# Graph neural network with edge attention, gated update and convolution layers

A Trainium2 kernel in raw Bass, and a series of changes to it. Each change is traced through the code, then its result is given.

The kernel sorts the edges into tiles of 128 and keeps one record per edge in DRAM tables, with node features, weights and one-hot selectors in SBUF. Five programs, `pool`, `sp`, `act`, `pe` and `dve`, run side by side: DVE builds one-hot matrices and scores, PE turns and multiplies them into PSUM banks, act copies results out, and SP and pool move records and messages. Loops over `T` edge tiles and `NB` node blocks are written as stages with leads, so that one engine prepares a tile while another uses an earlier one. Large buffers such as `Q`, `S`, `G` and `acc` are reused through views from phase to phase. Named semaphores with running counts order every hand-over between the engines and the DMA queues.

## The inputs

The reference program's inputs, by name, type and shape:

~~~text
x: float32 [3125, 256]
src: int32 [53125]
dst: int32 [53125]
edge_attr_8: float32 [53125, 8]
edge_type_16: int32 [53125]
edge_weight: float32 [53125]
L0_gnn_W: float32 [256, 256]
L0_gnn_b: float32 [256]
L1_gnn_Wq: float32 [256, 256]
L1_gnn_Wk: float32 [256, 256]
L1_gnn_Wv: float32 [256, 256]
L1_gnn_Wo: float32 [256, 256]
L2_gnn_relvectors: float32 [16, 256]
L2_gnn_w_ih: float32 [768, 256]
L2_gnn_w_hh: float32 [768, 256]
L2_gnn_b_ih: float32 [768]
L2_gnn_b_hh: float32 [768]
L3_gnn_W1: float32 [256, 128]
L3_gnn_b1: float32 [128]
L3_gnn_W2: float32 [128, 64]
L3_gnn_b2: float32 [64]
L3_gnn_fc1_w: float32 [64, 128]
L3_gnn_fc1_b: float32 [128]
L3_gnn_fc2_w: float32 [128, 256]
L3_gnn_fc2_b: float32 [256]
~~~

## The kernel

This version passes the check below. Parts that the changes do not touch are left out, as marked.

~~~python
from contextlib import ExitStack
import concourse.bass as bass
from concourse import mybir
F32 = mybir.dt.float32
I32 = mybir.dt.int32
BF16 = mybir.dt.bfloat16
F16 = mybir.dt.float16
ALU = mybir.AluOpType
ACT = mybir.ActivationFunctionType
AX = mybir.AxisListType
ET = mybir.EngineType
P = 128
EPS = 1e-5
BIG = float(2**100)
RECW = 13
R_SRC, R_DST, R_TYPE, R_W, R_POS, R_BIAS = 0, 1, 2, 3, 4, 5
U = 8
GR = 16
PR = 4
WIN = 4
AHEAD = WIN * U
GRP = 16
GT = 5
GW = GT * P
GH = GW // 2
CH = 64
CUT = 3 * P
SLOTS = 4
NA = 6
class Link:
    def __init__(self, eng, sem, done=0, turn=None, per_turn=0):
        self.eng, self.sem, self.done, self.turn, self.per_turn, self.n = eng, sem, done, turn, per_turn, 0
    def __call__(self, ins):
        self.n += 1
        ins.then_inc(self.sem, 1)
# ... lines 36 to 39 left out
    def put(self, ins):
        self.n += 1
        ins.then_inc(self.sem, 1)
    def join(self):
        self.eng.wait_ge(self.sem, self.done + self.n)
    def end(self):
        assert self.turn is None or self.n == self.per_turn, (self.n, self.per_turn)
class Step:
    def __init__(self, base, off):
        self.base, self.off = base, off
    def __mul__(self, k):
        return Step(self.base * k, self.off * k)
    def __add__(self, k):
        return self.base + (self.off + k)
    def __sub__(self, k):
        return self + -k
def ds(start, n):
    return bass.ds(start.base + start.off if isinstance(start, Step) else start, n)
def column(ap, t, width=1, first=0, n=1):
    if isinstance(t, int):
        return ap[:, t * width + first:t * width + first + n]
    return ap[:, t.off * width + first:][:, bass.ds(t.base * width, n)]
# ... lines 62 to 64 left out
    def peeled(begin, end):
        for t in range(begin, end):
            for lead, stage in stages:
                if 0 <= t + lead < steps:
                    stage(t + lead, (t + lead) % size, (t + lead) // size)
# ... lines 70 to 76 left out
def piped(steps, *stages, size=2):
    for t in range(-max(lead for lead, _ in stages), steps):
        for lead, stage in stages:
            if 0 <= t + lead < steps:
                stage(t + lead, (t + lead) % size, (t + lead) // size)
def gnn_kernel(nc, x, src, dst, edge_attr, edge_type, edge_weight, w0, b0, wq, wk, wv, wo, rel,
               w_ih, w_hh, b_ih, b_hh, w1, b1, w2, b2, fc1_w, fc1_b, fc2_w, fc2_b, out, debug=None):
    N, D = x.shape
    E, H = edge_attr.shape
    NREL = rel.shape[0]
    D1, D2, DF = w1.shape[1], w2.shape[1], fc1_w.shape[1]
    DH = D // H
    NB = -(-N // P)
    NLAST = N - (NB - 1) * P
    EC = E // P
    EREST = E - EC * P
    T = -(-(-(-E // P) + NB - 1) // GRP) * GRP
    TURNS = T // U
    NG = NB // GT
    NK = NB * NG
# ... lines 97 to 100 left out
    SCALE = float(DH) ** 0.5
    assert D == 256 and H * GRP == P and EREST < P
    tab_rec = nc.dram_tensor("tab_rec", (E + P, RECW), I32, kind="Internal").ap()
    MW = D + 2
    tab_m = nc.dram_tensor("tab_m", (E + P, MW), F32, kind="Internal").ap()
    tab_k = nc.dram_tensor("tab_k", (NB * P, D), F32, kind="Internal").ap()
    tab_v = nc.dram_tensor("tab_v", (NB * P, D), F32, kind="Internal").ap()
    tab_c = nc.dram_tensor("tab_c", (NK, 1), F32, kind="Internal").ap()
    tab_A = nc.dram_tensor("tab_A", (NG, NB, P, GW), F32, kind="Internal").ap()
    with ExitStack() as ctx:
        def sb(name, shape, dt=F32):
            return ctx.enter_context(nc.sbuf_tensor(name, shape, dt))
        def sem(name):
            return ctx.enter_context(nc.semaphore(name))
        X = sb("X", [P, NB * D])
        ACCW = D + H + NREL
        acc = sb("acc", [P, NB * ACCW])
        Q = sb("Q", [P, NB * D])
        S = sb("S", [P, T * H])
# ... lines 120 to 123 left out
        NWT = 10 + 2 * (3 * D // P)
        WT = sb("WT", [P, 2, NWT * P])
        W1 = sb("W1", [P, 2, D1])
        W2 = sb("W2", [P, D2])
        FC1 = sb("FC1", [D2, DF])
        FC2 = sb("FC2", [P, D])
        REL = sb("REL", [NREL, D])
        BO = {"ih": 0, "hh": 0, "b0": 0, "fc2": D, "fc1": 2 * D, "b1": 2 * D + DF, "b2": 0}
        BP = {"ih": 0, "hh": 1, "b0": 2, "fc2": 2, "fc1": 2, "b1": 2, "b2": 3}
        assert 2 * D + DF + D1 == 3 * D
        brow = sb("brow", [4, 3 * D])
        pick = sb("pick", [4, 4 * P])
        bcols = sb("bcols", [P, 3])
        wnat = Q[:, 0:NWT * D].rearrange("p (r n) -> p r n", n=D)
        G = sb("G", [P, GR, D + NREL])
        Gf = G[:, :, :].rearrange("p r n -> p (r n)")
        AB = Gf[:, 0:NA * GW].rearrange("p (r n) -> p r n", n=GW)
        BH = (EC + 1) // 2
        b_ohs = Gf[:, D + NREL:].bitcast(BF16)[:, 0:BH * NB].rearrange("p (t s) -> p t s", s=NB)
        b_ohg = Gf[:, D + NREL:].bitcast(BF16)[:, BH * NB:BH * (NB + NG)].rearrange("p (t g) -> p t g", g=NG)
        assert 2 * BH == EC + 1 and BH * (NB + NG) <= 2 * (GR - 1) * (D + NREL)
        oh = sb("oh", [P, U, P])
        ohT = sb("ohT", [P, 4, P])
        WW = D + H + NREL
        workf = sb("work", [P, 4 * WW])
        work = workf[:, :].rearrange("p (s n) -> p s n", s=4)
        srci = sb("srci", [P, T + U], I32)
        posi = sb("posi", [P, T + U], I32)
        gru = sb("gru", [P, 4 * D])
        prod = gru[:, :].rearrange("p (s n) -> p s n", s=4)
        small_t = gru[:, 0:T]
        sg_row = gru[0:1, T:2 * T]
        epsb = sb("epsb", [P, 1])
        ident = sb("ident", [P, P])
        ones = sb("ones", [P, P])
        iota_i = workf[:, 0:512].bitcast(I32)
        iota_f = sb("iota_f", [P, 512])
# ... lines 161 to 184 left out
        A = sb("A", [P, D])
        AT = sb("AT", [P, 2, P])
        XS = sb("XS", [P, D])
        XT = sb("XT", [P, 2, P])
        Y = sb("Y", [P, D])
        KV = sb("KV", [P, 2 * D])
        off = sb("off", [P, 4, 4])
        XT2 = oh[:, 0:2, :]
        TG = work[:, 1, 0:D]
        RT = acc[:, 0:2 * NB * P].rearrange("p (c n) -> p c n", c=2)
# ... lines 195 to 198 left out
        DB = S[:, 0:NB * P]
        W12 = KV[0:D2, 0:D]
        BB = KV[:, D:2 * D]
        FCT = A[:, 0:D2]
        FCB = A[:, P:2 * P]
# ... lines 204 to 214 left out
        GROUPS = T // GRP
# ... lines 216 to 219 left out
        DTW = P + 2
        MAXW = GROUPS * DTW // 2
        def turned_nodes(of, g):
            return of[:, 0:MAXW].bitcast(F16)[:, g * DTW:(g + 1) * DTW]
        def maxima(of, g):
            return of[:, MAXW + g * P:MAXW + (g + 1) * P]
        assert MAXW + GROUPS * P <= NB * D
        flags = dT
        AW = H + NREL
# ... lines 229 to 233 left out
        carry = workf[0:H, 0:2 * T].rearrange("p (a t) -> p a t", a=2)
        apart, broken = KV[0:H, 0:T], ohT[:, :, :].rearrange("p r n -> p (r n)")[0:H, 0:T]
        way = acc[0:H, tail + 2 * T:tail + 3 * T]
        assert tail + 2 * T <= NB * D and tail + 3 * T <= NB * ACCW and 2 * T <= 4 * WW and T <= 4 * P
        shares = gru[:, 0:2 * GRP * AW].rearrange("p (s t c) -> p s t c", s=2, t=GRP)
        padr = sb("padr", [P, RECW], I32)
        rest = acc[:, (EC + 1) * RECW:]
        recs = acc[:, 0:(EC + 1) * RECW].bitcast(I32).rearrange("p (t c) -> p t c", c=RECW)
        recsf = acc[:, 0:(EC + 1) * RECW].rearrange("p (t c) -> p t c", c=RECW)
        in_src = S[:, 0:EC + 1].bitcast(I32)
        in_dst = S[:, EC + 1:2 * (EC + 1)].bitcast(I32)
        in_typ = S[:, 2 * (EC + 1):3 * (EC + 1)].bitcast(I32)
        in_w = S[:, 3 * (EC + 1):4 * (EC + 1)]
        in_att = rec[:, 0:(EC + 1) * H].bitcast(F32)
        junk = S[:, 4 * (EC + 1):5 * (EC + 1)]
        tile_of = S[:, 5 * (EC + 1):6 * (EC + 1)]
        pos = S[:, 6 * (EC + 1):7 * (EC + 1)]
        run_to = rest[:, 0:EC + 1]
        in_it = rest[:, EC + 1:2 * (EC + 1)].bitcast(I32)
        ones_t = rest[:, 2 * (EC + 1):3 * (EC + 1)]
        PSA = ctx.enter_context(nc.psum_tensor("PSA", [P, 8 * 512], F32))
        PS = [PSA[:, 512 * i:512 * (i + 1)] for i in range(8)]
        kf = S[0:1, 0:T2]
        kk = S[:, T2:2 * T2].bitcast(I32)
        sk = S[:, 2 * T2:3 * T2].bitcast(I32)
        ohd = S[:, 3 * T2:3 * T2 + 4 * GW // 2].bitcast(BF16).rearrange("p (r n) -> p r n", n=GW)
        o2 = 3 * T2 + 4 * GW // 2
        ohs = S[:, o2:o2 + U * P // 2].bitcast(BF16).rearrange("p (r n) -> p r n", n=P)
        assert o2 + U * P // 2 <= T * H
        iota_h = gru[:, 0:GW // 2].bitcast(F16)
        iota_w = gru[:, GW // 2:GW // 2 + GW].bitcast(I32)
        def pairs(t):
            if isinstance(t, int) and t >= 512:
                return WT[:, 1, 2 * (t - 512):2 * (t - 512) + 2]
            return column(WT[:, 0, 0:1024], t, 2, 0, 2)
        block_sems = {}
        def s_(name):
            if name not in block_sems:
                block_sems[name] = sem(name)
            return block_sems[name]
# ... lines 274 to 284 left out
        def rows(ap, n):
            return ap.rearrange("(a n) -> a n", a=1)
# ... lines 287 to 295 left out
        NORMS = ["n1", "n2", "n3"]
        ROWS = [sem(f"rows{u}") for u in range(GR)]
# ... lines 298 to 311 left out
        def wait_old(eng, sem_, count):
            if not isinstance(count, int) or count > 0:
                eng.wait_ge(sem_, count + 0)
        def settle(eng):
            eng.sem_inc(passed, 1)
        def loaded(eng, row, t, most):
            _, values = nc.values_load_multi_w_load_instructions(column(row, t, 1, 0, U), engines=[eng],
                                                                 bass_reorder=False)
            return [v.with_bounds(min_val=0, max_val=most) for v in values]
        @block.gpsimd
        def _(pool):
            pool.memset(ident[:, :], 0.0).then_inc(blank, 1)
            pool.memset(tri[:, :], 1.0).then_inc(blank, 1)
            pool.memset(triP[:, :], 1.0).then_inc(blank, 1)
            pool.memset(pick[:, :], 0.0).then_inc(blank, 1)
            pool.memset(ones[:, :], 1.0).then_inc(consts, 1)
            pool.iota(iota_i, [[1, 512]], base=0, channel_multiplier=0).then_inc(blank, 1)
            pool.wait_ge(blank, 5)
            pool.affine_select(out=ident[:, :], in_=ident[:, :], compare_op=ALU.not_equal, fill=1.0, base=0,
                               pattern=[[-1, P]], channel_multiplier=1).then_inc(consts, 1)
            pool.affine_select(out=tri[:, :], in_=tri[:, :], compare_op=ALU.is_ge, fill=0.0, base=0,
                               pattern=[[1, NB]], channel_multiplier=-1).then_inc(consts, 1)
            pool.tensor_copy(iota_f[:, :], iota_i).then_inc(consts, 1)
            pool.affine_select(out=pick[:, :], in_=pick[:, :], compare_op=ALU.not_equal, fill=1.0, base=0,
                               pattern=[[-1, 4], [0, P]], channel_multiplier=1).then_inc(consts, 1)
            pool.affine_select(out=triP[:, :], in_=triP[:, :], compare_op=ALU.is_gt, fill=0.0, base=0,
                               pattern=[[1, P]], channel_multiplier=-1).then_inc(consts, 1)
            for t in range(T):
                if t % CH == 0:
                    pool.wait_ge(s_("places"), t // CH + 1)
                pool.wait_ge(pm.added, t + 1 + PR)
                pool.wait_ge(pm.oh, t + 1)
                pool.indirect_dma_start(tab_m[0:E, :],
                                        bass.IndirectOffsetOnAxis(ap=posi[:, t:t + 1], axis=0),
                                        G[:, t % GR, :MW], None, bounds_check=E - 1, oob_is_err=False
                                        ).then_inc(pm.rows[t % GR], 16)
            for r in range(GR):
# ... lines 349 to 370 left out
            def chunks(n):
                for i in range(n * NK, (n + 1) * NK):
                    if i >= NA:
                        pool.wait_ge(ab_used, i - NA + 1)
                    pool.dma_start(AB[:, i % NA, :], tab_A[i % NK // NB, i % NB]).then_inc(ab_in[i % NA], 16)
# ... lines 376 to 379 left out
            def __init__(self, eng, k):
                self.eng, self.k, self.held = eng, k, None
            def at(self, t, r):
                if r % U == 0:
                    self.held = loaded(self.eng, bs_row[self.k], t, NB - 1)
                return self.held[r % U]
        @block.sync
        def _(sp):
            sp.wait_ge(v_set, 1)
            nx = (NB - 1) * P
            sp.dma_start(X[:, 0:(NB - 1) * D].rearrange("p (b n) -> p b n", n=D),
                         x[0:nx, :].rearrange("(b p) n -> p b n", p=P)).then_inc(ld_x, 16)
            sp.dma_start(X[0:NLAST, (NB - 1) * D:NB * D], x[nx:N, :]).then_inc(ld_x, 16)
            for to, of in ((in_dst, dst), (in_src, src), (in_typ, edge_type), (in_w, edge_weight)):
                sp.dma_start(to[:, 0:EC], of[0:EC * P].rearrange("(p t) -> p t", t=EC)).then_inc(ld_e, 16)
                sp.dma_start(to[0:EREST, EC:EC + 1],
                             of[EC * P:E].rearrange("(p t) -> p t", t=1)).then_inc(ld_e, 16)
            sp.dma_start(in_att[:, 0:EC * H], edge_attr[0:EC * P, :].rearrange("(p t) h -> p (t h)", t=EC)
                         ).then_inc(ld_e, 16)
            sp.dma_start(in_att[0:EREST, EC * H:(EC + 1) * H], edge_attr[EC * P:E, :]).then_inc(ld_e, 16)
            sp.wait_ge(recs_done, 2)
            sp.dma_start(tab_rec[0:EC * P, :].rearrange("(p t) c -> p t c", t=EC), recs[:, 0:EC, :]
                         ).then_inc(rec_out, 16)
            sp.dma_start(tab_rec[EC * P:E, :], recs[0:EREST, EC, :]).then_inc(rec_out, 16)
            sp.dma_start(tab_rec[E:E + P, :], padr[:, :]).then_inc(rec_out, 16)
            sp.wait_ge(s_("pad_m"), 1)
            sp.dma_start(tab_m[E:E + P, :], G[:, 0, 0:MW]).then_inc(rec_out, 16)
            sp.wait_ge(rec_out, 64)
            sp.wait_ge(v_set, 3)
            for c in range(T // CH):
                if c > 1:
                    sp.wait_ge(rec_in[c % 2], 16 * CH * (c // 2))
                for t in range(c * CH, (c + 1) * CH, U):
                    first = loaded(ET.SP, as_row[0], t, E)
                    for u in range(U):
# ... lines 415 to 427 left out
            def store(ready, table, of):
                with sp.Fori(0, NB) as b:
                    sp.wait_ge(ready, b + 1)
                    for tb, o in zip(table, of):
                        sp.dma_start(tb[ds(b * P, P), :], o).then_inc(tabs, 16)
# ... lines 433 to 453 left out
        WMATS = [(w0, D), (wq, D), (wk, D), (wv, D), (wo, D), (w_ih, 3 * D), (w_hh, 3 * D)]
        WCOL = {}
# ... lines 456 to 460 left out
        def _(act):
            r = 0
            for w, n in WMATS:
                act.dma_start(wnat[:, r:r + n // P, :], w.rearrange("(r p) n -> p r n", p=P)).then_inc(ld_w, 16)
                r += n // P
            act.dma_start(W1[:, :, :], w1.rearrange("(c p) n -> p c n", p=P)).then_inc(ld_w, 16)
            act.dma_start(W2[:, :], w2).then_inc(ld_w, 16)
            act.dma_start(FC1[:, :], fc1_w).then_inc(ld_w, 16)
            act.dma_start(FC2[:, :], fc2_w).then_inc(ld_w, 16)
            act.dma_start(REL[:, :], rel).then_inc(ld_w, 16)
            for n, b in (("b0", b0), ("ih", b_ih), ("hh", b_hh), ("fc1", fc1_b), ("fc2", fc2_b), ("b1", b1), ("b2", b2)):
                act.dma_start(brow[BP[n]:BP[n] + 1, BO[n]:BO[n] + b.shape[0]], rows(b, b.shape[0])).then_inc(ld_w, 16)
            for k, b in enumerate((b1, b2, fc1_b)):
                act.dma_start(bcols[0:b.shape[0], k:k + 1], b.rearrange("(p o) -> p o", o=1)).then_inc(ld_w, 16)
            for r in range(NWT):
                act.wait_ge(wt_t, r + 1)
                act.copy(WT[:, :, r * P:(r + 1) * P],
                         PS[r % 4][:, 0:2 * P].rearrange("p (c n) -> p c n", c=2)).then_inc(wt_c, 1)
            def norm_std(name):
                def stage(b, r, turn):
                    act.wait_ge(s_("var"), b + (NORMS.index(name) * NB + 1))
                    act.activation(mv[:, 2:3], mv[:, 1:2], ACT.Sqrt, bias=epsb[:, 0:1]).then_inc(s_("std"), 1)
                return stage
            def turned(name):
                def stage(t, r, turn):
                    act.wait_ge(s_(name + "_ohT"), t + 1)
                    act.wait_ge(s_(name + "_sel"), t + (1 + U - 4))
                    act.copy(ohT[:, r % 4, :], PS[r % 2][:, 0:P]).then_inc(s_(name + "_ohTc"), 1)
                return stage
            act.wait_ge(s_("places"), 1)
            act.sem_inc(s_("send_ohTc"), 2)
            staged(act, T, U, (0, turned("send")))
            def clear(k):
                return act.mul(PS[4 + k % SLOTS][:, 0:D], iota_f[:, 0:D], 0.0)
# ... lines 495 to 504 left out
            def n1_sums(b, r, turn):
                settle(act)
                act.copy(A[:, :], acc[:, ds(b * ACCW, D)]).then_inc(s_("n1_a"), 1)
            def n1_sums_turned(b, r, turn):
                act.wait_ge(s_("n1_aT"), b + 1)
                wait_old(act, s_("n1_h"), b)
                act.copy(AT[:, :, :], PS[0][:, 0:D].rearrange("p (c n) -> p c n", c=2)).then_inc(s_("n1_aTc"), 1)
            def n1_rows_turned(b, r, turn):
                act.wait_ge(s_("n1_xT"), b + 1)
                wait_old(act, s_("n1_qkv"), b)
                act.copy(XT[:, :, :], PS[2][:, 0:D].rearrange("p (c n) -> p c n", c=2)).then_inc(s_("n1_xTc"), 1)
            def n1_out(b, r, turn):
                act.wait_ge(s_("n1_qkv"), b + 1)
                act.mul(Q[:, ds(b * D, D)], PS[3][:, 0:D], SCALE).then_inc(s_("n1_q"), 1)
                wait_old(act, tabs, b * 32)
                act.copy(KV[:, :], PS[4][:, 0:2 * D]).then_inc(s_("n1_kv"), 1)
# ... lines 521 to 523 left out
            def scores_turned(g):
                act.wait_ge(s_("m_T"), g + 1)
                act.copy(S[:, g * P:(g + 1) * P], PS[2][:, 0:P]).then_inc(s_("m_Tc"), 1)
                act.copy(turned_nodes(acc, g)[:, 1:P + 1], PS[3][:, 0:P]).then_inc(s_("m_Tc"), 1)
            def keys_groups(t, r, turn):
                if r == 6 and turn > 0:
                    scores_turned(turn - 1)
# ... lines 531 to 537 left out
            def exponentials(g):
                act.wait_ge(s_("p_x"), g + 1)
                if g > 0:
                    act.wait_ge(s_("p_T"), g)
                act.activation(sg[:, :], sT[:, :], ACT.Exp).then_inc(s_("p_e"), 1)
# ... lines 543 to 551 left out
            def n2_turned(b, r, turn):
                act.wait_ge(s_("n2_aT"), b + 1)
                wait_old(act, s_("n2_h"), b)
                act.copy(AT[:, :, :], PS[0][:, 0:D].rearrange("p (c n) -> p c n", c=2)).then_inc(s_("n2_aTc"), 1)
# ... lines 556 to 604 left out
            def n3_rows_turned(b, r, turn):
                act.wait_ge(s_("n3_xT"), b + 1)
                wait_old(act, s_("n3_h1"), b)
                act.copy(XT2[:, :, :], PS[5][:, 0:D].rearrange("p (c n) -> p c n", c=2)).then_inc(s_("n3_xTc"), 1)
# ... lines 609 to 614 left out
            def n5_std(g):
                act.wait_ge(s_("n5_var"), g + 1)
                act.activation(lnmv[:, :, 2], lnmv[:, :, 1], ACT.Sqrt, bias=epsb[:, 0:1]).then_inc(s_("n5_std"), 1)
# ... lines 618 to 626 left out
        def _(pe):
            pe.wait_ge(consts, 6)
            pe.wait_ge(ld_w, 16 * 22)
            for r in range(NWT):
                if r >= 4:
                    pe.wait_ge(wt_c, r - 3)
                pe.transpose(PS[r % 4][:, 0:P], wnat[:, r, 0:P], ident[:, :])
                pe.transpose(PS[r % 4][:, P:2 * P], wnat[:, r, P:2 * P], ident[:, :]).then_inc(wt_t, 1)
            for k in range(2):
                pe.wait_ge(s_("v_cnt"), k + 1)
                pe.matmul(PS[5][0:NB, 0:1], cntn[k][:, :], ones[:, 0:1], start=True, stop=True).then_inc(pe_set, 1)
                pe.wait_ge(s_("v_nt"), 2 * k + 1)
                pe.matmul(PS[5][0:NB, 8:9], tri[:, :], small[0:NB, 1:2], start=True, stop=True).then_inc(pe_set, 1)
                pe.wait_ge(s_("v_nt"), 2 * k + 2)
                pe.wait_ge(wt_c, NWT)
                pe.matmul(PS[6][0:1, 0:T], ones[0:NB, 0:1], past, start=True, stop=True)
                pe.matmul(PS[7][0:1, 0:T], small[0:NB, 2:3], past, start=True, stop=True)
                pe.matmul(PS[7][0:1, T:T + NB], small[0:NB, 3:4], ident[0:NB, 0:NB], start=True, stop=True)
                pe.matmul(PS[4][:, 0:T], ones[0:NB, :], past, start=True, stop=True).then_inc(pe_set, 1)
            pe.wait_ge(v_set, 3)
            pe.matmul(PS[4][:, 0:NB], triP[:, :], cntn[1][:, :], start=True, stop=True)
            pe.matmul(PS[5][:, 0:NB], ones[:, :], cntn[1][:, :], start=True, stop=True).then_inc(pe_set, 1)
            for half in range(2):
                pe.wait_ge(s_("b_ohs"), half + 1)
                for c in range(BH):
                    last = pe.matmul(PS[3][0:NB, 0:NG], b_ohs[:, c, :], b_ohg[:, c, :],
                                     start=(half == 0 and c == 0), stop=(half == 1 and c == BH - 1))
                last.then_inc(s_("b_pe"), 1)
            def bias(ps, name, n, off=0):
                k = BP[name]
                pe.matmul(ps, pick[0:k + 1, k * P:(k + 1) * P], brow[0:k + 1, BO[name] + off:BO[name] + off + n], start=True, stop=False)
            def times(ps, aT, name, off, n, start, stop=True):
                c0 = WCOL[name] + off
                for c in range(2):
                    last = pe.matmul(ps, aT[:, c, :], WT[:, c, c0:c0 + n],
                                     start=(start and c == 0), stop=(stop and c == 1))
                return last
            def turn2(ps, a):
                pe.transpose(ps[:, 0:P], a[:, 0:P], ident[:, :])
                return pe.transpose(ps[:, P:2 * P], a[:, P:2 * P], ident[:, :])
            def take():
                pe.sem_inc(p0.used, AHEAD)
                pe.wait_ge(s_("take_tab"), 1)
                for t in range(T):
                    r = t % U
                    if r == 0:
                        _, at = nc.values_load_multi_w_load_instructions(
                            tz[:, 2 * t:2 * (t + U)], engines=[ET.PE], min_val=0, max_val=512 * (SLOTS + 3),
                            skip_runtime_bounds_check_because="both columns are clamped when the table is made",
                            bass_reorder=False)
                    tile, slot = at[2 * r:2 * r + 2]
                    pe.wait_ge(p0.added, tile & 255)
                    pe.wait_ge(p0.oh, t + 1)
                    settle(pe)
                    pe.wait_ge(p0.rows[r], p0.base[r] + t // U * 16 + 16)
# ... lines 682 to 699 left out
            def itself(of, w, g, banks):
                for j in range(GT):
                    ps = PS[banks + (j >= 3)][0:w, (j - 3 * (j >= 3)) * P:(j - 3 * (j >= 3) + 1) * P]
                    pe.matmul(ps, of(g * GT + j), ident[:, :], start=False, stop=False)
            def turns(name):
                def stage(t, r, turn):
                    pe.wait_ge(s_(name + "_1h"), t + 1)
                    pe.wait_ge(s_(name + "_ohTc"), t + 1)
                    pe.transpose(PS[r % 2][:, 0:P], oh[:, r, :], ident[:, :]).then_inc(s_(name + "_ohT"), 1)
                return stage
            tiles = Tiles(ET.PE, 0)
            def pick_rows(t, r, turn):
                tile = tiles.at(t, r)
                pe.wait_ge(s_("send_ohTc"), t + 3)
                pe.wait_ge(pm.added, t + 1)
                pe.matmul(PS[4 + r % PR][:, 0:D], ohT[:, r % 4, :], X[:, ds(tile * D, D)],
                          start=True, stop=True).then_inc(s_("send_sel"), 1)
            pe.wait_ge(s_("places"), 1)
            pe.wait_ge(ld_x, 32)
            pe.sem_inc(s_("send_sel"), U)
            staged(pe, T, U, (1, turns("send")), (0, pick_rows))
            take()
            pe.wait_ge(s_("b_v"), 1)
            pe.matmul(PS[0][0:NK, 0:1], triP[0:NK, 0:NK], bcol[0:NK, 0:1], start=True, stop=True).then_inc(s_("b_pe"), 1)
            pe.wait_ge(s_("b_v"), 2)
            for c in range(2):
                pe.matmul(PS[1 + c][0:1, 0:T2H], ones[0:NK, 0:1], S[0:NK, c * T2H:(c + 1) * T2H], start=True, stop=True)
                pe.matmul(PS[4 + c][0:1, 0:T2H], bcol[0:NK, 1:2], S[0:NK, c * T2H:(c + 1) * T2H], start=True, stop=True)
            pe.matmul(PS[6][0:1, 0:NK], bcol[0:NK, 2:3], ident[0:NK, 0:NK], start=True, stop=True).then_inc(s_("b_pe"), 1)
            def n1_turn_sums(b, r, turn):
                pe.wait_ge(s_("n1_a"), b + 1)
                wait_old(pe, s_("n1_aTc"), b)
                turn2(PS[0], A).then_inc(s_("n1_aT"), 1)
            def n1_w0(b, r, turn):
                pe.wait_ge(s_("n1_aTc"), b + 1)
                wait_old(pe, s_("n1_y"), b - 1)
                ps = PS[(1, 5)[r]][:, 0:D]
                bias(ps, "b0", D)
                times(ps, AT, "w0", 0, D, False).then_inc(s_("n1_h"), 1)
            def n1_turn_rows(b, r, turn):
                pe.wait_ge(s_("n1_ln"), b + 1)
                wait_old(pe, s_("n1_xTc"), b)
                turn2(PS[2], XS).then_inc(s_("n1_xT"), 1)
# ... lines 743 to 763 left out
            def keys_groups(t, r, turn):
                if r == 4 and turn > 0:
                    turn_scores(turn - 1)
# ... lines 767 to 772 left out
            for k in range(GRP):
                last = pe.matmul(PS[k // 4][0:H, k % 4 * 4 * GROUPS:(k % 4 + 1) * 4 * GROUPS],
                                 ident[:, k * H:(k + 1) * H], near[:, :], start=True, stop=True)
            pe.matmul(PS[4][0:H, 0:T], ones[0:1, 0:H], prod_row, start=True, stop=True).then_inc(s_("m_far"), 1)
            pe.wait_ge(s_("m_carry"), 1)
            for k in range(GRP):
# ... lines 779 to 781 left out
            def turn_shares(g):
                pe.wait_ge(s_("p_e"), g + 1)
                if g > 1:
                    pe.wait_ge(s_("p_c"), g - 1)
                pe.transpose(PS[g % 2][:, 0:P], sg[:, :], ident[:, :]).then_inc(s_("p_T"), 1)
# ... lines 787 to 800 left out
            def n2_wo(b, r, turn):
                pe.wait_ge(s_("n2_aTc"), b + 1)
                wait_old(pe, s_("n2_y"), b - 1)
                times(PS[1 + r][:, 0:D], AT, "wo", 0, D, True).then_inc(s_("n2_h"), 1)
            def n2_turn(b, r, turn):
                pe.wait_ge(s_("n2_a"), b + 1)
                wait_old(pe, s_("n2_aTc"), b)
                turn2(PS[0], A).then_inc(s_("n2_aT"), 1)
# ... lines 809 to 821 left out
            bias(PS[0][:, 0:D], "fc2", D)
            pe.matmul(PS[0][:, 0:D], FCB, FC2[:, :], start=False, stop=True).then_inc(s_("c_T"), 1)
            pe.wait_ge(s_("c_Tc"), 10)
            pe.wait_ge(s_("b_v"), 4)
# ... lines 826 to 833 left out
            for t in range(T2):
# ... lines 835 to 845 left out
                pe.matmul(PSA[:, bass.ds(slot + 512, GH)], ohs[:, t % U, :], ohd[:, t % 4, GH:GW],
                          start=False, stop=True, skip_group_check=True).then_inc(b_step, 1)
            pe.wait_ge(b_ev, SLOTS + NK)
            def x_part(c):
                return lambda s: X[:, s * D + c * P:s * D + (c + 1) * P]
            def h_part(at, w):
                return lambda s: Q[:, s * D + at:s * D + at + w]
            for g in range(NG):
                def relations():
                    for c in range(2):
                        for h, (at, to) in enumerate(((0, CUT), (CUT, GW))):
                            pe.matmul(PS[4 * (g % 2) + 2 * c + h][:, 0:to - at], REL[:, c * P:(c + 1) * P],
                                      cT[:, g * GW + at:g * GW + to], start=False, stop=False)
                def evicted(k):
                    if g > 1:
                        pe.wait_ge(dn_ev, 4 * (g - 2) + k + 1)
                dense(0, g, (x_part(0), x_part(1)), 4 * (g % 2), evicted, relations, lambda: None)
            pe.wait_ge(dn_ev, 4 * NG)
            for i in range(7):
                n = min(512, NB * P - 512 * i)
                pe.matmul(PS[i][:, 0:n], ones[0:NREL, :], cT[:, 512 * i:512 * i + n], start=True, stop=True
                          ).then_inc(s_("db"), 1)
            def n3_gates(b, r, turn):
                pe.wait_ge(s_("n3_aTc"), b + 1)
                wait_old(pe, s_("n3_n"), b - 1)
                rz, nn = PS[(3, 6)[r]], PS[(4, 7)[r]]
                at, xt = RT[:, :, b * P:(b + 1) * P], (XT, AT)[r]
                pe.matmul(rz[:, 0:2 * D], ones[0:2, :], brow[0:2, 0:2 * D], start=True, stop=False)
                times(rz[:, 0:2 * D], at, "ih", 0, 2 * D, False, stop=False)
                times(rz[:, 0:2 * D], xt, "hh", 0, 2 * D, False)
                bias(nn[:, 0:D], "ih", D, 2 * D)
                times(nn[:, 0:D], at, "ih", 2 * D, D, False)
                bias(nn[:, D:2 * D], "hh", D, 2 * D)
                times(nn[:, D:2 * D], xt, "hh", 2 * D, D, False).then_inc(s_("n3_g"), 1)
            def n3_turn_in(b, r, turn):
                if b > 1:
                    pe.wait_ge(s_("n3_aTc"), b - 1)
                turn2(PS[r], X[:, b * D:(b + 1) * D]).then_inc(s_("n3_aT"), 1)
            def n3_turn_rows(b, r, turn):
                pe.wait_ge(s_("n3_ln"), b + 1)
                wait_old(pe, s_("n3_xTc"), b)
                turn2(PS[5], XS).then_inc(s_("n3_xT"), 1)
# ... lines 888 to 915 left out
                    def scaled(k):
                        if g > 1:
                            pe.wait_ge(s_(taken), 2 * (g - 2) + k + 1)
# ... lines 919 to 925 left out
        def _(dve):
            lk = s_("v_link")
            link = Link(dve, lk)
            NOEDGE = 1 << 20
            link(dve.memset(in_dst[:, EC:EC + 1], NOEDGE))
            link(dve.memset(in_src[:, EC:EC + 1], NOEDGE))
            link(dve.memset(in_typ[:, EC:EC + 1], 0))
            link(dve.memset(in_w[:, EC:EC + 1], 0.0))
            link(dve.memset(in_att[:, EC * H:(EC + 1) * H], 0.0))
            link(dve.memset(padr[:, :], 0))
            link(dve.memset(padr[:, R_DST:R_DST + 1].bitcast(F32), float(NOEDGE)))
            link(dve.memset(epsb[:, :], EPS))
            link(dve.memset(dT[:, :], -1.0))
            dve.memset(X[:, (NB - 1) * D:NB * D], 0.0).then_inc(v_set, 1)
            dve.wait_ge(ld_e, 160)
            link(dve.tensor_copy(recsf[:, :, R_SRC], in_src))
            link(dve.tensor_copy(recsf[:, :, R_DST], in_dst))
            link(dve.tensor_copy(recsf[:, :, R_TYPE], in_typ))
            link(dve.tensor_copy(recsf[:, :, R_W], in_w))
            dve.tensor_copy(recsf[:, :, R_BIAS:], in_att.rearrange("p (t h) -> p t h", h=H)).then_inc(recs_done, 1)
            dve.wait_ge(recs_done, 1)
            for k, field in ((0, in_dst), (1, in_src)):
                link(dve.tensor_copy(in_it, field))
                link(dve.tensor_scalar(in_it, in_it, 7, None, ALU.arith_shift_right))
                link(dve.tensor_copy(tile_of, in_it))
                for b in range(NB):
                    link(dve.tensor_scalar(junk, tile_of, float(b), None, ALU.is_equal, ALU.add,
                                           accum_out=cntn[k][:, b:b + 1]))
                dve.sem_inc(s_("v_cnt"), 1)
            link(dve.memset(G[:, 0, :], float(NOEDGE)))
            dve.sem_inc(s_("pad_m"), 1)
            for k in range(2):
                dve.wait_ge(pe_set, 3 * k + 1)
                link(dve.tensor_scalar(smalli[0:NB, 0:1], PS[5][0:NB, 0:1], float(P - 1), None, ALU.add))
                link(dve.tensor_scalar(smalli[0:NB, 1:2], smalli[0:NB, 0:1], 7, None, ALU.arith_shift_right))
                link(dve.tensor_copy(small[0:NB, 1:2], smalli[0:NB, 1:2]))
                dve.scalar_tensor_tensor(small[0:NB, 2:3], small[0:NB, 1:2], float(-P), PS[5][0:NB, 0:1],
                                         ALU.mult, ALU.add).then_inc(s_("v_nt"), 1)
                dve.wait_ge(pe_set, 3 * k + 2)
# ... lines 965 to 968 left out
                dve.wait_ge(pe_set, 3 * k + 3)
                link(dve.tensor_scalar(bs_row[k][:, :], PS[6][0:1, 0:T], float(NB - 1), None, ALU.min))
                link(dve.scalar_tensor_tensor(sg_row[:, :], iota_f[0:1, 0:T], float(P), PS[7][0:1, 0:T],
                                              ALU.mult, ALU.add))
                link(dve.tensor_scalar(as_row[k][:, :], sg_row[:, :], float(E), None, ALU.min))
                link(dve.tensor_copy(tile_end[:, :], PS[7][0:1, T:T + NB]))
                link(dve.tensor_scalar((dstl, offs)[k][:, :], PS[4][:, 0:T], float(NB - 1), -float(P),
                                       ALU.min, ALU.mult))
            dve.sem_inc(v_set, 2)
            dve.wait_ge(pe_set, 7)
            link(dve.tensor_copy(cnt[:, :], PS[5][:, 0:NB]))
            link(dve.tensor_tensor_scan(place[:, :], ones[:, 0:NB], cnt[:, :], -1.0, ALU.mult, ALU.add))
            link(dve.tensor_tensor(place[:, :], place[:, :], cnt[:, :], ALU.subtract))
            link(dve.tensor_tensor(place[:, :], place[:, :], PS[4][:, 0:NB], ALU.add))
            link(dve.memset(ones_t, 1.0))
            link(dve.memset(pos, 0.0))
            for b in range(NB):
                link(dve.tensor_scalar(junk, tile_of, float(b), None, ALU.is_equal))
                link(dve.tensor_tensor_scan(run_to, ones_t, junk, place[:, b:b + 1], ALU.mult, ALU.add))
                link(dve.tensor_tensor(run_to, run_to, junk, ALU.mult))
                link(dve.tensor_tensor(pos, pos, run_to, ALU.add))
            dve.tensor_copy(recs[:, :, R_POS], pos).then_inc(recs_done, 1)
            link(dve.tensor_scalar(bcol[:, 0:NG], iota_f[:, 0:NG], float(GW), None, ALU.mult))
            for half in range(2):
                if half:
                    dve.wait_ge(s_("b_pe"), 1)
                cols = slice(half * BH, (half + 1) * BH)
                dve.tensor_tensor(b_ohs, iota_f[:, None, 0:NB].to_broadcast([P, BH, NB]),
                                  tile_of[:, cols, None].to_broadcast([P, BH, NB]), ALU.is_equal
                                  ).then_inc(s_("b_g"), 1)
                dve.tensor_tensor(b_ohg, in_dst[:, cols, None].to_broadcast([P, BH, NG]),
                                  bcol[:, None, 0:NG].to_broadcast([P, BH, NG]), ALU.is_ge
                                  ).then_inc(s_("b_g"), 1)
                dve.wait_ge(s_("b_g"), 2 * half + 2)
                dve.sem_inc(s_("b_ohs"), 1)
            dve.wait_ge(s_("b_pe"), 2)
            link(dve.memset(bcol[:, 0:6], 0.0))
            link(dve.tensor_copy(bcol[0:NB, 0:NG], PS[3][0:NB, 0:NG]))
            link(dve.tensor_tensor(bcol[0:NB, 0:NG], bcol[0:NB, 0:NG], bcol[0:NB, 1:NG + 1], ALU.subtract))
            dve.sem_inc(s_("b_cnt"), 1)
            dve.wait_ge(v_set, 3)
            link(dve.memset(posi[:, T:], 0))
            def places(c):
                dve.wait_ge(rec_in[c % 2], 16 * CH * (c // 2 + 1))
                k = slice(c * CH, (c + 1) * CH)
                link(dve.tensor_tensor(dstl[:, k], dstl[:, k], recf3[:, k, R_DST], ALU.add))
# ... lines 1015 to 1025 left out
            def onehot(ready):
                def stage(t, r, turn):
                    dve.tensor_scalar(oh[:, r % U, :], iota_f[:, 0:P], column(dstl, t), None,
                                      ALU.is_equal).then_inc(ready, 1)
                return stage
            def add_up(p, w, k=0):
# ... lines 1032 to 1046 left out
            def message(t, r, turn):
# ... lines 1048 to 1052 left out
                dve.tensor_scalar(G[:, r, D:MW], column(recf, t, RECW, R_SRC, 2),
                                  1.0, None, ALU.mult).then_inc(pm.oh, 1)
            def next_places(t, r, turn):
                if t % CH == CH - 16 and t // CH + 1 < T // CH:
                    places(t // CH + 1)
            dve.sem_inc(pm.added, PR)
            piped(T, (4, onehot(s_("send_1h"))), (0, message), (0, next_places), size=GR)
            dve.wait_ge(pm.oh, T)
            link(dve.tensor_scalar(tz3[:, :, 0], bs_row[1], 1, None, ALU.add))
            link(dve.tensor_scalar(tz3[:, :, 1], bs_row[1], SLOTS - 1, None, ALU.bitwise_and))
# ... lines 1063 to 1066 left out
            def onehot_src(t, r, turn):
                dve.wait_ge(p0.rows[r], turn * 16 + (p0.base[r] + 16))
                dve.wait_ge(p0.used, t + (AHEAD + 1 - U))
                dve.tensor_scalar(oh[:, r, :], iota_f[:, 0:P], G[:, r, D:D + 1], column(offs, t), ALU.subtract,
                                  ALU.is_equal).then_inc(p0.oh, 1)
            staged(dve, T, U, (0, onehot_src))
            dve.wait_ge(ld_x, 32)
# ... lines 1074 to 1120 left out
            def score(t, r, turn):
                dve.wait_ge(pk.used, t + (1 + AHEAD))
                dve.tensor_reduce(column(S, t, H, 0, H),
                                  prod[:, r % 4, :].rearrange("p (h d) -> p h d", h=H), AX.X, ALU.add
                                  ).then_inc(s_("keys_red"), 1)
# ... lines 1126 to 1147 left out
            def keys_groups(t, r, turn):
                if r == 1 and turn > 0:
                    group_scores(turn - 1)
                if r == 9 and turn > 0:
                    group_maxima(turn - 1)
# ... lines 1153 to 1197 left out
            def softmax(g):
# ... lines 1199 to 1205 left out
                if g > 0:
                    dve.wait_ge(s_("p_e"), g)
                dve.tensor_tensor(sT[:, :], S[:, g * P:(g + 1) * P], ms[:, :], ALU.subtract).then_inc(s_("p_x"), 1)
                if g > 1:
                    dve.wait_ge(pv.used, (g - 1) * GRP + AHEAD)
                dve.tensor_tensor(shares[:, g % 2, :, H:AW], iota_f[:, None, 0:NREL].to_broadcast([P, GRP, NREL]),
                                  recf3[:, g * GRP:(g + 1) * GRP, R_TYPE:R_TYPE + 1].to_broadcast([P, GRP, NREL]),
                                  ALU.is_equal).then_inc(s_("p_ty"), 1)
            def weigh(t, r, turn):
                if r == 0:
# ... lines 1216 to 1222 left out
            def vals_groups(t, r, turn):
                if r == 2 and turn + 1 < GROUPS:
                    softmax(turn + 1)
# ... lines 1226 to 1279 left out
            def ends(t, r, turn):
                pair = pairs(t)
                dve.wait_ge(b_step, t + 5)
                dve.tensor_scalar(ohd[:, r % 4, :], iota_h, pair[:, 1:2], None, ALU.is_equal).then_inc(b_oh, 1)
                dve.tensor_scalar(ohs[:, r, :], iota_h[:, 0:P], pair[:, 0:1], None, ALU.is_equal).then_inc(b_oh, 1)
            for t in range(T2):
                ends(t, t % U, t // U)
# ... lines 1287 to 1309 left out
            def n3_features(b, r, turn):
                dve.wait_ge(s_("n3_h1"), b + 1)
                dve.tensor_scalar(Q[:, ds(b * D, D1)], PS[2][:, 0:D1], dinv[:, ds(b, 1)], None, ALU.mult
                                  ).then_inc(s_("n3_h"), 1)
# ... lines 1314 to 1360 left out
_INS = ['x', 'src', 'dst', 'edge_attr_8', 'edge_type_16', 'edge_weight', 'L0_gnn_W', 'L0_gnn_b', 'L1_gnn_Wq',
# ... lines 1362 to 1364 left out
def kernel(**inputs):
# ... lines 1366 to 1371 left out
    for name in _INS:
        a = _np.ascontiguousarray(inputs[name])
        arrays[f"in_{name}_dram"] = a
        args.append(nc.dram_tensor(f"in_{name}_dram", a.shape, _mybir.dt.from_np(a.dtype), kind="ExternalInput").ap())
    out = nc.dram_tensor("out_0_dram", tuple(inputs['x'].shape), _mybir.dt.float32, kind="ExternalOutput").ap()
# ... lines 1377 to 1380 left out
~~~

## The check

Each version is built for the chip and then run in the instruction-level simulator with its race detector on. The run must end, and the outputs must be finite and agree with the reference within bounds. A version can fail by a data race (a PSUM bank conflict among them), a semaphore race, a deadlock, NaN or inf, wrong values, a read of memory that it has not written, or a refusal by the build. The simulator fills memory that was never written with NaN and refuses most reads of bytes that still belong to an earlier tile.

## Change 1, to the kernel above

~~~diff
--- before.py
+++ after.py
@@ -131,9 +131,13 @@
         BO = {"ih": 0, "hh": 0, "b0": 0, "fc2": D, "fc1": 2 * D, "b1": 2 * D + DF, "b2": 0}
         BP = {"ih": 0, "hh": 1, "b0": 2, "fc2": 2, "fc1": 2, "b1": 2, "b2": 3}
         assert 2 * D + DF + D1 == 3 * D
-        brow = sb("brow", [4, 3 * D])
-        pick = sb("pick", [4, 4 * P])
         bcols = sb("bcols", [P, 3])
+        bsplit = sb("bsplit", [12, 3 * D], BF16)
+        bpick = sb("bpick", [12, 5 * P], BF16)
+        bpart = Q[0:4, 0:3 * (3 * D) // 2].bitcast(BF16).rearrange("p (k n) -> p k n", k=3)
+        brest = Q[0:4, 2048:2048 + 3 * D]
+        bcast = Q[0:4, 4096:4096 + 5 * P // 2].bitcast(BF16)
+        assert NWT * D >= 4096 + 5 * P // 2
         wnat = Q[:, 0:NWT * D].rearrange("p (r n) -> p r n", n=D)
         G = sb("G", [P, GR, D + NREL])
         Gf = G[:, :, :].rearrange("p r n -> p (r n)")
@@ -144,6 +148,8 @@
         assert 2 * BH == EC + 1 and BH * (NB + NG) <= 2 * (GR - 1) * (D + NREL)
         oh = sb("oh", [P, U, P])
         ohT = sb("ohT", [P, 4, P])
+        brow = oh[:, :, :].rearrange("p r n -> p (r n)")[0:4, 0:3 * D]
+        pick = ohT[:, :, :].rearrange("p r n -> p (r n)")[0:4, :]
         WW = D + H + NREL
         workf = sb("work", [P, 4 * WW])
         work = workf[:, :].rearrange("p (s n) -> p s n", s=4)
@@ -397,6 +403,10 @@
             sp.dma_start(in_att[:, 0:EC * H], edge_attr[0:EC * P, :].rearrange("(p t) h -> p (t h)", t=EC)
                          ).then_inc(ld_e, 16)
             sp.dma_start(in_att[0:EREST, EC * H:(EC + 1) * H], edge_attr[EC * P:E, :]).then_inc(ld_e, 16)
+            sp.wait_ge(s_("b_split"), 1)
+            for k in range(3):
+                sp.dma_start(bsplit[4 * k:4 * k + 4, :], bpart[:, k, :]).then_inc(s_("b_bias"), 16)
+                sp.dma_start(bpick[4 * k:4 * k + 4, :], bcast).then_inc(s_("b_bias"), 16)
             sp.wait_ge(recs_done, 2)
             sp.dma_start(tab_rec[0:EC * P, :].rearrange("(p t) c -> p t c", t=EC), recs[:, 0:EC, :]
                          ).then_inc(rec_out, 16)
@@ -468,6 +478,7 @@
             act.dma_start(FC1[:, :], fc1_w).then_inc(ld_w, 16)
             act.dma_start(FC2[:, :], fc2_w).then_inc(ld_w, 16)
             act.dma_start(REL[:, :], rel).then_inc(ld_w, 16)
+            act.wait_ge(v_set, 1)
             for n, b in (("b0", b0), ("ih", b_ih), ("hh", b_hh), ("fc1", fc1_b), ("fc2", fc2_b), ("b1", b1), ("b2", b2)):
                 act.dma_start(brow[BP[n]:BP[n] + 1, BO[n]:BO[n] + b.shape[0]], rows(b, b.shape[0])).then_inc(ld_w, 16)
             for k, b in enumerate((b1, b2, fc1_b)):
@@ -654,7 +665,8 @@
                 last.then_inc(s_("b_pe"), 1)
             def bias(ps, name, n, off=0):
                 k = BP[name]
-                pe.matmul(ps, pick[0:k + 1, k * P:(k + 1) * P], brow[0:k + 1, BO[name] + off:BO[name] + off + n], start=True, stop=False)
+                pe.matmul(ps, bpick[:, k * P:(k + 1) * P], bsplit[:, BO[name] + off:BO[name] + off + n],
+                          start=True, stop=False)
             def times(ps, aT, name, off, n, start, stop=True):
                 c0 = WCOL[name] + off
                 for c in range(2):
@@ -726,6 +738,7 @@
                 pe.matmul(PS[1 + c][0:1, 0:T2H], ones[0:NK, 0:1], S[0:NK, c * T2H:(c + 1) * T2H], start=True, stop=True)
                 pe.matmul(PS[4 + c][0:1, 0:T2H], bcol[0:NK, 1:2], S[0:NK, c * T2H:(c + 1) * T2H], start=True, stop=True)
             pe.matmul(PS[6][0:1, 0:NK], bcol[0:NK, 2:3], ident[0:NK, 0:NK], start=True, stop=True).then_inc(s_("b_pe"), 1)
+            pe.wait_ge(s_("b_bias"), 96)
             def n1_turn_sums(b, r, turn):
                 pe.wait_ge(s_("n1_a"), b + 1)
                 wait_old(pe, s_("n1_aTc"), b)
@@ -870,7 +883,7 @@
                 wait_old(pe, s_("n3_n"), b - 1)
                 rz, nn = PS[(3, 6)[r]], PS[(4, 7)[r]]
                 at, xt = RT[:, :, b * P:(b + 1) * P], (XT, AT)[r]
-                pe.matmul(rz[:, 0:2 * D], ones[0:2, :], brow[0:2, 0:2 * D], start=True, stop=False)
+                pe.matmul(rz[:, 0:2 * D], bpick[:, 4 * P:5 * P], bsplit[:, 0:2 * D], start=True, stop=False)
                 times(rz[:, 0:2 * D], at, "ih", 0, 2 * D, False, stop=False)
                 times(rz[:, 0:2 * D], xt, "hh", 0, 2 * D, False)
                 bias(nn[:, 0:D], "ih", D, 2 * D)
@@ -936,6 +949,7 @@
             link(dve.memset(padr[:, R_DST:R_DST + 1].bitcast(F32), float(NOEDGE)))
             link(dve.memset(epsb[:, :], EPS))
             link(dve.memset(dT[:, :], -1.0))
+            link(dve.memset(brow[:, :], 0.0))
             dve.memset(X[:, (NB - 1) * D:NB * D], 0.0).then_inc(v_set, 1)
             dve.wait_ge(ld_e, 160)
             link(dve.tensor_copy(recsf[:, :, R_SRC], in_src))
@@ -952,6 +966,15 @@
                     link(dve.tensor_scalar(junk, tile_of, float(b), None, ALU.is_equal, ALU.add,
                                            accum_out=cntn[k][:, b:b + 1]))
                 dve.sem_inc(s_("v_cnt"), 1)
+            dve.wait_ge(wt_t, NWT)
+            link(dve.tensor_copy(bpart[:, 0, :], brow[:, :]))
+            link(dve.tensor_tensor(brest, brow[:, :], bpart[:, 0, :], ALU.subtract))
+            link(dve.tensor_copy(bpart[:, 1, :], brest))
+            link(dve.tensor_tensor(brest, brest, bpart[:, 1, :], ALU.subtract))
+            link(dve.tensor_copy(bpart[:, 2, :], brest))
+            link(dve.tensor_copy(bcast[:, 0:4 * P], pick[:, :]))
+            link(dve.tensor_tensor(bcast[:, 4 * P:5 * P], pick[:, 0:P], pick[:, P:2 * P], ALU.add))
+            dve.sem_inc(s_("b_split"), 1)
             link(dve.memset(G[:, 0, :], float(NOEDGE)))
             dve.sem_inc(s_("pad_m"), 1)
             for k in range(2):
~~~

The change feeds the bias matmuls from three BF16 parts in `bsplit` with selectors in `bpick`, and moves `brow` and `pick` into `oh` and `ohT`. Two things are to be checked: whether `brow` and `pick` are complete before the splitting reads them and stay intact until it ends, and whether `bpart` and `bcast` in `Q` are free when written and untouched until the `b_bias` DMAs finish.

`brow` is now 768 columns of `oh` on four partitions and `pick` the 512 of `ohT`. DVE zeroes `brow`, then the memset of `X` raises `v_set`; `act.wait_ge(v_set, 1)` holds the seven bias DMAs until then. The Trainium skill, "PSUM — Partial Sum Buffer", makes VectorE's queue strict FIFO. The DMAs count into `ld_w`, and PE waits for `16 * 22` and for `consts` 6, one of them `pick`'s, before a transpose can raise `wt_t`. So `dve.wait_ge(wt_t, NWT)`, with 22, finds both complete. `onehot` rewrites `oh` later in DVE's stream, and `turned` rewrites `ohT` only through `send_1h` and `send_ohT`.

`Q` held `wnat`. The same page has matmuls complete in program order, so `wt_t` at 22 means that every transpose has read it before `bpart` and `bcast` are written.

SP waits for `b_split` and issues 3 × 2 DMAs of 16; PE waits for 96 before its n1 stages, and `n1_out` refills `Q` from their results. The zeroed tail of row 3 keeps all twelve contracted rows finite.

Verdict: it passes the check.

Result: the version passed the check.

## Change 2, on top of change 1

~~~diff
--- before.py
+++ after.py
@@ -23,7 +23,7 @@
 GT = 5
 GW = GT * P
 GH = GW // 2
-CH = 64
+CH = 32
 CUT = 3 * P
 SLOTS = 4
 NA = 6
@@ -257,6 +257,9 @@
         run_to = rest[:, 0:EC + 1]
         in_it = rest[:, EC + 1:2 * (EC + 1)].bitcast(I32)
         ones_t = rest[:, 2 * (EC + 1):3 * (EC + 1)]
+        mask2 = [junk, G[:, 1:3, :].rearrange("p r n -> p (r n)")[:, 0:EC + 1]]
+        run2 = [run_to, G[:, 3:5, :].rearrange("p r n -> p (r n)")[:, 0:EC + 1]]
+        mult = G[:, 5:7, :].rearrange("p r n -> p (r n)")[:, 0:EC + 1]
         PSA = ctx.enter_context(nc.psum_tensor("PSA", [P, 8 * 512], F32))
         PS = [PSA[:, 512 * i:512 * (i + 1)] for i in range(8)]
         kf = S[0:1, 0:T2]
@@ -342,6 +345,13 @@
                                pattern=[[-1, 4], [0, P]], channel_multiplier=1).then_inc(consts, 1)
             pool.affine_select(out=triP[:, :], in_=triP[:, :], compare_op=ALU.is_gt, fill=0.0, base=0,
                                pattern=[[1, P]], channel_multiplier=-1).then_inc(consts, 1)
+            for b in range(NB):
+                pool.wait_ge(s_("pos_r"), b + 1)
+                if b > 0:
+                    pool.wait_ge(s_("pos_a"), b)
+                pool.tensor_tensor(mult, run2[b % 2], mask2[b % 2], ALU.mult).then_inc(s_("pos_m"), 1)
+                pool.wait_ge(s_("pos_m"), b + 1)
+                pool.tensor_tensor(pos, pos, mult, ALU.add).then_inc(s_("pos_a"), 1)
             for t in range(T):
                 if t % CH == 0:
                     pool.wait_ge(s_("places"), t // CH + 1)
@@ -1006,10 +1016,13 @@
             link(dve.memset(ones_t, 1.0))
             link(dve.memset(pos, 0.0))
             for b in range(NB):
-                link(dve.tensor_scalar(junk, tile_of, float(b), None, ALU.is_equal))
-                link(dve.tensor_tensor_scan(run_to, ones_t, junk, place[:, b:b + 1], ALU.mult, ALU.add))
-                link(dve.tensor_tensor(run_to, run_to, junk, ALU.mult))
-                link(dve.tensor_tensor(pos, pos, run_to, ALU.add))
+                if b > 1:
+                    dve.wait_ge(s_("pos_m"), b - 1)
+                dve.tensor_scalar(mask2[b % 2], tile_of, float(b), None, ALU.is_equal).then_inc(s_("pos_e"), 1)
+                dve.wait_ge(s_("pos_e"), b + 1)
+                dve.tensor_tensor_scan(run2[b % 2], ones_t, mask2[b % 2], place[:, b:b + 1], ALU.mult, ALU.add
+                                       ).then_inc(s_("pos_r"), 1)
+            dve.wait_ge(s_("pos_a"), NB)
             dve.tensor_copy(recs[:, :, R_POS], pos).then_inc(recs_done, 1)
             link(dve.tensor_scalar(bcol[:, 0:NG], iota_f[:, 0:NG], float(GW), None, ALU.mult))
             for half in range(2):
~~~

The change halves `CH` to 32 and splits the `pos` loop, with masks and scans on DVE and the multiply and add on the pool engine. Two things are to be checked: whether `pos_e`, `pos_r`, `pos_m` and `pos_a` order every write and reuse of `mask2`, `run2`, `mult` and `pos`, and whether the `rec_in` and `places` counts agree among all engines at the new `CH`.

Round `b` on DVE writes `mask2[b % 2]`, waits for `pos_e` at `b + 1`, then scans into `run2[b % 2]` and raises `pos_r`. Pool waits for `pos_r` at `b + 1` before it multiplies, and for `pos_a` at `b` before it overwrites `mult`; its add waits for `pos_m` at `b + 1`. DVE reuses a half at `b > 1` after `pos_m` reaches `b - 1`, which is the multiply of round `b - 2`, itself behind that round's scan. `pos_a` also chains the adds into `pos`. DVE waits for `pos_a` at `NB` before it copies `pos` and before `b_ohs` overwrites `G` from row 1; the pad DMA reads only row 0.

A chunk is now 32 tiles, four groups of `U`. SP waits for 512 on `rec_in[0]` at `c = 2`; `places` waits for 512 at chunk 0 and 1024 at chunk 2, the same unit. `next_places` calls chunk k at tile 32k − 16, while `onehot`, four ahead, reaches 32k at iteration 32k − 4. Tile 32k − 16 reuses the `G` row of tile 32k − 32, which pool scatters before its `places` wait at 32k. The kernel cuts `T` into 64s, so 32 leaves no tail.

Verdict: it passes the check.

Result: the version passed the check.

## Change 3, on top of change 1

~~~diff
--- before.py
+++ after.py
@@ -478,7 +478,6 @@
             act.dma_start(FC1[:, :], fc1_w).then_inc(ld_w, 16)
             act.dma_start(FC2[:, :], fc2_w).then_inc(ld_w, 16)
             act.dma_start(REL[:, :], rel).then_inc(ld_w, 16)
-            act.wait_ge(v_set, 1)
             for n, b in (("b0", b0), ("ih", b_ih), ("hh", b_hh), ("fc1", fc1_b), ("fc2", fc2_b), ("b1", b1), ("b2", b2)):
                 act.dma_start(brow[BP[n]:BP[n] + 1, BO[n]:BO[n] + b.shape[0]], rows(b, b.shape[0])).then_inc(ld_w, 16)
             for k, b in enumerate((b1, b2, fc1_b)):
~~~

The change removes the `act` wait on `v_set` that stood before the DMAs loading the biases into `brow`. Two things are to be checked: whether the DVE memset of `brow` is still ordered before those DMAs write its rows, and whether DVE's wait for `wt_t` to reach `NWT` ensures that `brow` holds every loaded bias when the copies into `bpart` read it.

`brow` is the first 768 columns of `oh` on partitions 0 to 3. DVE zeroes all of them as the tenth `link` of its program, and the next memset, of `X`, raises `v_set`. Act's program now begins with seven `WMATS` DMAs, then `W1`, `W2`, `FC1`, `FC2` and `REL`, and its thirteenth DMA writes `b0` into `brow[2:3, 0:256]`, partition 2 of `oh`. All thirteen are issued one after another with no `wait_ge` among them, so neither `v_set` nor `lk` stands between DVE's memset and this DMA. Both write the same bytes and either may land last. That is a data race on `oh`.

`dve.wait_ge(wt_t, NWT)` needs 22 pairs of transposes, which PE starts only after `pe.wait_ge(ld_w, 16 * 22)`, so every bias DMA has landed before the copies into `bpart`. That orders load before split, not zeroing before load. With the load first and the zeros second, `ld_w` still reads 352 and `bpart` takes zeros for `b0`. The unordered pair of writes is met first, at the head of both programs.

Verdict: it fails with a data race.

Result: the version failed with a data race.

~~~text
RaceCondition: Single-core race (core 0)
WRITE(oh) without proper synchronization with prior op WRITE(oh) which is DVE instruction #10, but this WRITE is only synchronized with DVE instructions through #0. The current op is SDMA packets on HWDGE queue of Activation (qActDynamicHW) engines 0 (#12 on engine 0).
Prior Instruction I-45933 : DVE Memset wait:S[v_link]>=9 out=[dt.float32@oh_set:[[1024, 4], [1, 768]]] mode=Const constant=0  update:S[v_link]++1
Current Instruction I-10768 : ACT DMACopy out=[dt.float32@oh_set+2048:[[1024, 1], [1, 256]]] in=[dt.float32@in_L0_gnn_b_dram_set:[[256, 1], [1, 256]]] queue=qActDynamicHW mode=Copy oob_is_err=True cce_op=AluOpType.bypass single_packet=False ant_dge_precooked=True  update:S[ld_w]+=16
~~~
